# A change to a kernel

A Trainium2 kernel in raw Bass. Each change is traced through the code before it is run; then its result is given, and at the end why.

## The inputs

From the reference program:

~~~python
kernel_name = 'mk_conv_seq_d1_conv_nhwc64_3f3014'
_drawn_inputs = setup_inputs
def setup_inputs(seed: int = 0):
    np.random.seed(seed)
    _w = jnp.asarray
    def _rec_inputs():
        import jax
        import jax.numpy as jnp
        _gk = jax.random.key(seed)
        x = -8.161e-05 + 0.9999 * jax.random.normal(jax.random.fold_in(_gk, 1), (8, 512, 207, 64), jnp.float32)
        return x
    x = _rec_inputs()
    def _L0_conv_setup():
        import jax, jax.numpy as jnp
        import numpy as np
        from jax import lax
        _DEC_LO = np.array([-0.010597401784997278, 0.032883011666982945, 0.030841381835986965, -0.18703481171888114, -0.02798376941698385, 0.6308807679295904, 0.7148465705525415, 0.23037781330885523], dtype=np.float32)
        _DEC_HI = np.array([-0.23037781330885523, 0.7148465705525415, -0.6308807679295904, -0.02798376941698385, 0.18703481171888114, 0.030841381835986965, -0.032883011666982945, -0.010597401784997278], dtype=np.float32)
        _L = 8
        _LEVEL = 3
        _ANA_K = jnp.asarray(np.stack([_DEC_LO[::-1].copy(), _DEC_HI[::-1].copy()]))[:, None, :]
        _SYN_K = jnp.asarray(np.stack([_DEC_LO, _DEC_HI]))[None, :, :]
        def _dwt(sig):
            out = lax.conv_general_dilated(sig[:, None, :], _ANA_K, (2,), [(_L - 2, _L - 1)], dimension_numbers=('NCH', 'OIH', 'NCH'))
            return (out[:, 0], out[:, 1])
        def _idwt(ca, cd):
            lhs = jnp.stack([ca, cd], axis=1)
            out = lax.conv_general_dilated(lhs, _SYN_K, (1,), [(1, 1)], lhs_dilation=(2,), dimension_numbers=('NCH', 'OIH', 'NCH'))
            return out[:, 0]
        key = jax.random.key(seed)
        ks = jax.random.split(key, 4)
        B, T, N, D = (8, 512, 207, 64)
        x = jax.random.normal(ks[0], (B, T, N, D), dtype=jnp.float32)
        component_weights = jax.random.normal(ks[1], (_LEVEL + 1, 1, 1, D, 1), dtype=jnp.float32) * 0.2
        proj_w = jax.random.normal(ks[2], (D, D), dtype=jnp.float32) * (1.0 / np.sqrt(D).astype(np.float32))
        proj_b = jax.random.normal(ks[3], (D,), dtype=jnp.float32) * 0.01
        return {'x': x, 'component_weights': component_weights, 'proj_w': proj_w, 'proj_b': proj_b}
    _L0_conv_all = _L0_conv_setup()
    _L0_conv_in = {k: v for k, v in _L0_conv_all.items() if k in ('component_weights', 'proj_w', 'proj_b', )}
    del _L0_conv_all
    return {
        "x": x,
        "L0_conv_component_weights": _L0_conv_in["component_weights"],
        "L0_conv_proj_w": _L0_conv_in["proj_w"],
        "L0_conv_proj_b": _L0_conv_in["proj_b"],
    }
def setup_inputs(seed=0):
    import zlib
    import numpy as np
    out = dict(_drawn_inputs(seed))
    spreads = {}
    factors = {'L0_conv_proj_b': 4.73}
    for name, (base, spread) in spreads.items():
        noise = np.random.default_rng([zlib.crc32(name.encode()), seed]).standard_normal(out[name].shape)
        drawn = base * np.exp(spread * noise) if base else spread * noise
        out[name] = jnp.asarray(drawn.astype(out[name].dtype))
    for name, factor in factors.items():
        out[name] = (out[name] * factor).astype(out[name].dtype)
    return out
~~~

## The kernel

This version passes the check below. Parts that the changes do not touch are left out, as marked.

~~~python
import concourse.bass as bass
from concourse import mybir
from contextlib import ExitStack
import itertools
import numpy as np
BATCH, TIME, NODES, CHANNELS = 8, 512, 207, 64
LEVELS = 3
COMPONENTS = LEVELS + 1
PERIOD = 2 ** LEVELS
WINDOW = 128
WINDOWS = TIME // WINDOW
HALF = WINDOW // 2
STEP = HALF // PERIOD
CORE = [STEP, STEP, 2 * STEP, 4 * STEP]
HALO = [6, 6, 5, 3]
HALO_COLS = sum(HALO)
HALF_COLS = HALF + HALO_COLS
QUAD = 32
PART_WINDOWS = 2
PARTS = WINDOWS // PART_WINDOWS
PART_COLS = PART_WINDOWS * WINDOW + HALO_COLS
SEAM = PART_WINDOWS * WINDOW
TAIL_AT = PART_COLS + SEAM
PAIR_COLS = TAIL_AT + QUAD
PAIR = 2 * CHANNELS
PAIRS = 4
GROUP = PAIRS * PAIR
NODE_COLS = GROUP // 2
ORDER = [2, 3, 0, 1]
PLACE = [ORDER.index(w) for w in range(WINDOWS)]
UNITS = [(2, 3), (0, 1)]
LATE, EARLY = 0, 1
HIGH_AT, AGAIN_AT, LOW_AT, BIAS_AT = 0, HALO_COLS, 2 * HALO_COLS, 3 * HALO_COLS
BIAS_PARTS = 3
SLOTS = 4
SLOT_NODES = 18
SLOT_PAIRS = SLOT_NODES // 2
SLOT = SLOT_NODES * CHANNELS
SLOTS_ALL = BATCH * NODES // SLOT_NODES
TURNS = SLOTS_ALL // SLOTS
GROUPS = SLOTS * SLOT_PAIRS // PAIRS
COEF_SETS = 3
SETS = 3
TURN_USES = GROUPS // SETS
LOOP_SLOT = 144
DEC_LO = np.array([-0.010597401784997278, 0.032883011666982945, 0.030841381835986965, -0.18703481171888114,
                   -0.02798376941698385, 0.6308807679295904, 0.7148465705525415, 0.23037781330885523], np.float32)
DEC_HI = np.array([-0.23037781330885523, 0.7148465705525415, -0.6308807679295904, -0.02798376941698385,
# ... lines 49 to 68 left out
    cols = []
# ... lines 70 to 102 left out
    first = 0
# ... lines 104 to 109 left out
def wavelet_mix(nc, x, comp_w, w_t, bias, analysis_m, synthesis_m, edge_m, out):
    fp32 = mybir.dt.float32
    fp32r = mybir.dt.float32r
    ALU = mybir.AluOpType
    ACT = mybir.ActivationFunctionType
    ENG = mybir.EngineType
    def by_window(ap):
        return ap.rearrange("b (w p) n d -> b p w (n d)", p=WINDOW)
    x_view, out_view = by_window(x), by_window(out)
    with ExitStack() as ctx:
        def sb(name, shape, dtype=fp32):
            return ctx.enter_context(nc.sbuf_tensor(name, shape, dtype))
        def pb(name, shape):
            return ctx.enter_context(nc.psum_tensor(name, shape, fp32))
        def sem(name):
            return ctx.enter_context(nc.semaphore(name))
# ... lines 126 to 141 left out
        coefs_sb = sb("coefs_sb", [PAIR, COEF_SETS * PAIRS, PAIR_COLS])
        proj_hi = [[sb(f"proj_hi{w}_{i}", [WINDOW, GROUP], fp32r) for i in range(SETS)] for w in range(WINDOWS)]
        proj_lo = [[sb(f"proj_lo{w}_{i}", [WINDOW, GROUP], fp32r) for i in range(SETS)] for w in range(WINDOWS)]
        tail_sb = sb("tail_sb", [QUAD, GROUP])
        tail_lo = [sb(f"tail_lo{i}", [QUAD, GROUP], fp32r) for i in range(SETS)]
        stack_sb = sb("stack_sb", [2 * HALF, 2 * SETS, GROUP], fp32r)
        coefs_ps = pb("coefs_ps", [PAIR, PARTS, 512])
# ... lines 149 to 167 left out
        stored = [sem(f"stored{s}") for s in range(SLOTS)]
        half_analysed = sem("half_analysed")
        analysed = sem("analysed")
        scaled = sem("scaled")
        seamed = sem("seamed")
        projected = sem("projected")
        hi_copied = sem("hi_copied")
        lo_copied = sem("lo_copied")
        turned = sem("turned")
        tail_hi_copied = sem("tail_hi_copied")
        tail_lo_copied = sem("tail_lo_copied")
        edge_moved = {w: sem(f"edge_moved{w}") for w in (1, 2, 3)}
        edges_sent = [[sem(f"edges_sent{u}_{i}") for i in range(SETS)] for u in range(2)]
        half_synthesised = sem("half_synthesised")
        synthesised = sem("synthesised")
        summed = sem("summed")
        SLOT_DMAS = 2
        WARM_UP = 8
        LAST_NODES = PAIRS * 2
        FIRST_NODES = [0, 4, 10, SLOT_NODES]
        EDGE_SENDS = 4 * 16
        STACK_DMAS = 2 * BIAS_PARTS
        half_rows = [slice(0, HALF), slice(HALF, 2 * HALF)]
        node_rows = [slice(0, CHANNELS), slice(CHANNELS, 2 * CHANNELS)]
        def coefs_of(g, p):
            return coefs_sb[:, (g % COEF_SETS) * PAIRS + p, :]
        def own_cols(w):
            at = (w // PART_WINDOWS) * PART_COLS + (w % PART_WINDOWS) * WINDOW
            return slice(at, at + WINDOW)
        first_banks = [[coefs_ps[:, 0, :], coefs_ps[:, 1, :]], [proj_ps[0][:, 0, :], proj_ps[0][:, 1, :]],
                       [proj_ps[1][:, 0, :], proj_ps[1][:, 1, :]], [synth_ps[0][:, :], synth_ps[1][:, :]]]
        def proj_of(w):
            return proj_ps[PLACE[w] % 2]
        def stack_of(g, u):
            return stack_sb[:, u * SETS + g % SETS, :]
        def build_scale(engine, part):
# ... lines 204 to 213 left out
        def _(sp):
            def slot_views(k, view, first=0, last=SLOT_NODES):
                s = k % SLOTS
                node = k * SLOT_NODES + first
                end = k * SLOT_NODES + last
                parts = []
                while node < end:
                    b, n = node // NODES, node % NODES
                    count = min(end - node, NODES - n)
                    at = s * SLOT + (node - k * SLOT_NODES) * CHANNELS
                    parts.append((view[b, :, :, n * CHANNELS:(n + count) * CHANNELS],
                                  x_sb[:, :, at:at + count * CHANNELS]))
                    node += count
                return parts
            def halves(parts):
                if len(parts) == SLOT_DMAS:
                    return parts
                (dram, slot), = parts
                return [(dram[:, 0:2, :], slot[:, 0:2, :]), (dram[:, 2:4, :], slot[:, 2:4, :])]
            def load_slot(k):
                for dram, slot in halves(slot_views(k, x_view)):
                    sp.dma_start(slot, dram).then_inc(loaded[k % SLOTS], 16)
            def store_slot(k):
                for dram, slot in halves(slot_views(k, out_view)):
                    sp.dma_start(dram, slot).then_inc(stored[k % SLOTS], 16)
            for i in range(3):
                (dram, slot), = slot_views(0, x_view, FIRST_NODES[i], FIRST_NODES[i + 1])
                sp.dma_start(slot, dram).then_inc(first_loaded[i], 16)
            sp.wait_ge(consts_loaded, 16 * 2)
            load_slot(1)
            sp.wait_ge(rest_built, 2)
            sp.wait_ge(bias_split, 2)
            sp.wait_ge(stacks_cleared, 2)
            for half in range(2):
                for part in range(BIAS_PARTS):
                    row = half * HALF + BIAS_AT + part
                    each = bias_parts[:, part, :].bitcast(fp32).unsqueeze(1).to_broadcast([1, 2 * SETS, GROUP])
                    sp.dma_start(stack_sb[row:row + 1, :, :].bitcast(fp32), each).then_inc(stacks_set, 16)
            for k in range(2, SLOTS - 1):
                load_slot(k)
            for k in range(SLOTS_ALL):
                turn, s = k // SLOTS, k % SLOTS
                groups = turn * GROUPS + -(-(s + 1) * SLOT_PAIRS // PAIRS)
                ahead = k + SLOTS - 1
                if ahead < SLOTS_ALL:
                    if k > 0:
                        before = k - 1
                        sp.wait_ge(stored[before % SLOTS], (before // SLOTS + 1) * 16 * SLOT_DMAS)
                    load_slot(ahead)
                if k == SLOTS_ALL - 1:
                    break
                sp.wait_ge(summed, groups * WINDOWS)
                store_slot(k)
            last_k, groups = SLOTS_ALL - 1, TURNS * GROUPS
            (dram, slot), = slot_views(last_k, out_view, 0, SLOT_NODES - LAST_NODES)
            sp.wait_ge(summed, (groups - 1) * WINDOWS)
            sp.dma_start(dram, slot).then_inc(stored[SLOTS - 1], 16)
            (dram, slot), = slot_views(last_k, out_view, SLOT_NODES - LAST_NODES, SLOT_NODES)
            for done, first in ((2, 2), (4, 0)):
                sp.wait_ge(summed, (groups - 1) * WINDOWS + done)
                sp.dma_start(dram[:, first:first + 2, :], slot[:, first:first + 2, :]).then_inc(stored[SLOTS - 1], 16)
            for s in range(SLOTS - 1):
                sp.wait_ge(stored[s], TURNS * 16 * SLOT_DMAS)
            sp.wait_ge(stored[SLOTS - 1], (TURNS - 1) * 16 * SLOT_DMAS + 16 * 3)
        @block.gpsimd
        def _(pool):
            nc.gpsimd.memset(stack_sb[:, EARLY * SETS:(EARLY + 1) * SETS, :].bitcast(fp32), 0.0).then_inc(stacks_cleared, 1)
            pool.wait_ge(comp_loaded, 2 * 16)
            build_scale(nc.gpsimd, 0).then_inc(scale_built, 1)
            def add_seam(turn, g, p):
                done = (turn * GROUPS + g) * PAIRS + p
                coefs = coefs_of(g, p)
                halo, own = coefs[:, SEAM:SEAM + HALO_COLS], coefs[:, PART_COLS:PART_COLS + HALO_COLS]
                pool.wait_ge(scaled, done + 1)
                nc.gpsimd.tensor_tensor(own, halo, own, ALU.add).then_inc(seamed, 1)
            def split_tail(turn, g):
                pool.wait_ge(tail_hi_copied, turn * GROUPS + g + 1)
                nc.gpsimd.tensor_tensor(tail_lo[g % SETS][0:HALO_COLS, :], tail_sb[0:HALO_COLS, :],
                                        stack_of(g, LATE)[0:HALO_COLS, :].bitcast(fp32),
                                        ALU.subtract).then_inc(tail_lo_copied, 1)
            def await_edge(turn, g, w):
                pool.wait_ge(hi_copied, (turn * GROUPS + g) * WINDOWS + (PLACE[w] + 1))
                pool.wait_ge(lo_copied, (turn * GROUPS + g) * WINDOWS + (PLACE[w] + 1))
            def await_tail(turn, g):
                pool.wait_ge(tail_lo_copied, turn * GROUPS + g + 1)
            def send_edge(g, u, half, high, low):
                sent = edges_sent[u][g % SETS]
                for at, source in ((AGAIN_AT, high), (LOW_AT, low)):
                    rows = slice(half * HALF + at, half * HALF + at + HALO_COLS)
                    pool.dma_start(stack_of(g, u)[rows, :].bitcast(fp32),
                                   source[0:HALO_COLS, :].bitcast(fp32)).then_inc(sent, 16)
            def send_window(g, w, u, half):
                send_edge(g, u, half, proj_hi[w][g % SETS], proj_lo[w][g % SETS])
            def send_tail(g):
                send_edge(g, LATE, 0, stack_of(g, LATE), tail_lo[g % SETS])
            def turn_of(turn, first=False, last=False):
                for g in range(GROUPS):
                    def seam_ahead(p):
                        if g + 1 < GROUPS:
                            add_seam(turn, g + 1, p)
                        elif not last:
                            add_seam(turn + 1, 0, p)
                    behind = (turn, g - 1) if g > 0 else (turn - 1, GROUPS - 1)
                    if not (first and g == 0):
                        await_edge(*behind, 1)
                    seam_ahead(0)
                    if not (first and g == 0):
                        send_window(behind[1], 1, EARLY, 1)
                    await_edge(turn, g, 3)
                    seam_ahead(1)
                    send_window(g, 2, EARLY, 0)
                    send_window(g, 3, LATE, 1)
                    split_tail(turn, g)
                    await_tail(turn, g)
                    seam_ahead(2)
                    send_tail(g)
                    seam_ahead(3)
            for p in range(PAIRS):
                add_seam(0, 0, p)
            turn_of(0, first=True)
            with nc.Fori(1, TURNS - 1, engines=(ENG.Pool,), hint_back_edge=True) as turn:
                turn_of(turn)
            turn_of(TURNS - 1, last=True)
            await_edge(TURNS - 1, GROUPS - 1, 1)
            send_window(GROUPS - 1, 1, EARLY, 1)
        @block.tensor
        def _(pe):
            pe.wait_ge(warm_cleared, 1)
# ... lines 342 to 355 left out
            def analyse_first(turn, g, p, first):
                local = g * PAIRS + p
                slot = local // SLOT_PAIRS
                if first and slot == 0:
                    for i in range(3):
                        if 2 * local == FIRST_NODES[i]:
                            pe.wait_ge(first_loaded[i], 16)
                elif local % SLOT_PAIRS == 0:
                    before = 0 if slot == 0 else 16 * SLOT_DMAS
                    pe.wait_ge(loaded[slot], turn * (16 * SLOT_DMAS) + before)
                bank = None
                if first and g == 0:
                    bank = first_banks[p]
                else:
                    pe.wait_ge(scaled, (turn * GROUPS + g) * PAIRS + p)
                cols = pair_cols(g, p)
                analyse_half(0, 0, True, False, bank)(cols)
                analyse_half(2, 1, True, False, bank)(cols)
                analyse_half(1, 0, False, False, bank)(cols)
                analyse_half(3, 1, False, False, bank)(cols).then_inc(half_analysed, 1)
            def analyse_second(turn, g, p, first=False):
                pe.wait_ge(half_analysed, (turn * GROUPS + g) * PAIRS + (p + 1))
                bank = first_banks[p] if first and g == 0 else None
                cols = pair_cols(g, p)
                analyse_half(2, 0, False, False, bank)(cols)
                analyse_half(0, 1, False, False, bank)(cols)
                analyse_half(3, 0, False, True, bank)(cols)
                analyse_half(1, 1, False, True, bank)(cols).then_inc(analysed, 1)
            def project(turn, g, w, pairs, first):
                group = turn * GROUPS + g
                if pairs[0] == 0:
                    if w in UNITS[LATE]:
                        if not (first and g == 0):
                            pe.wait_ge(lo_copied, group * WINDOWS + (PLACE[w] - 1))
                    else:
                        pe.wait_ge(lo_copied, group * WINDOWS + (PLACE[w] - 1))
                        if w == ORDER[3]:
                            pe.wait_ge(turned, group + 1)
                for p in pairs:
                    if w == ORDER[0]:
                        pe.wait_ge(seamed, group * PAIRS + (p + 1))
                    for node in range(2):
                        out_cols = proj_of(w)[:, node, 0:NODE_COLS].rearrange("k (h p c) -> k h p c", h=2, p=PAIRS)
                        rows = node_rows[node]
                        mm = nc.tensor.matmul(out_cols[:, :, p, :], coefs_of(g, p)[rows, own_cols(w)],
                                              w_sb[rows, rows].rearrange("k (h c) -> k h c", h=2),
                                              start=True, stop=True, skip_group_check=True)
                if pairs[-1] == PAIRS - 1 and w != ORDER[1]:
                    mm.then_inc(projected, 1)
            def project_tail(g):
                at = (g % COEF_SETS) * PAIRS
                for node in range(2):
                    rows = node_rows[node]
                    mm = nc.tensor.matmul(proj_of(ORDER[1])[:, node, NODE_COLS:NODE_COLS + PAIRS * QUAD], w_sb[rows, :],
                                          coefs_sb[rows, at:at + PAIRS, TAIL_AT:TAIL_AT + QUAD],
                                          start=True, stop=True, skip_group_check=True)
                mm.then_inc(projected, 1)
# ... lines 413 to 418 left out
            def synthesise_first(turn, g, u, steps, first):
                group = turn * GROUPS + g
                if steps[0] == 0:
                    pe.wait_ge(lo_copied, group * WINDOWS + (2 * u + 2))
                    if not (first and g == 0 and u == 0):
                        pe.wait_ge(summed, group * WINDOWS + 2 * u)
                for step in steps:
                    weight, low, high = products(g, u)[step]
                    nc.tensor.matmul(synth_ps[0][:, :], weight[half_rows[0], :], low[half_rows[0], :],
                                     start=step == 0, stop=False, skip_group_check=True)
                    mm = nc.tensor.matmul(synth_ps[1][:, :], weight[half_rows[1], :], high[half_rows[1], :],
                                          start=step == 0, stop=False, skip_group_check=True)
                if steps[-1] == 2:
                    mm.then_inc(half_synthesised, 1)
            def synthesise_second(turn, g, u):
                group = turn * GROUPS + g
                pe.wait_ge(half_synthesised, group * 2 + (u + 1))
                for weight, low, high in products(g, u):
                    nc.tensor.matmul(synth_ps[1][:, :], weight[half_rows[0], :], high[half_rows[0], :],
                                     start=False, stop=False, skip_group_check=True)
                    nc.tensor.matmul(synth_ps[0][:, :], weight[half_rows[1], :], low[half_rows[1], :],
                                     start=False, stop=False, skip_group_check=True)
                if u == LATE:
                    pe.wait_ge(tail_hi_copied, group + 1)
                    pe.wait_ge(edge_moved[3], group + 1)
                else:
                    pe.wait_ge(edge_moved[2], group + 1)
                    pe.wait_ge(edge_moved[1], group + 1)
                pe.wait_ge(edges_sent[u][g % SETS], (turn * TURN_USES + (g // SETS + 1)) * EDGE_SENDS)
                stack = stack_of(g, u)
                nc.tensor.matmul(synth_ps[1][:, :], edge_all[half_rows[0], :], stack[half_rows[0], :],
                                 start=False, stop=True, skip_group_check=True)
                nc.tensor.matmul(synth_ps[0][:, :], edge_all[half_rows[1], :], stack[half_rows[1], :],
                                 start=False, stop=True, skip_group_check=True).then_inc(synthesised, 1)
            def turn_of(turn, first=False, last=False):
                for g in range(GROUPS):
                    start = first and g == 0
                    opening = first and g == 1
                    behind = (turn, g - 1) if g > 0 else (turn - 1, GROUPS - 1)
                    ahead = (turn, g + 1) if g + 1 < GROUPS else (turn + 1, 0)
                    early = first and g + 1 < GROUPS
                    def first_ahead(p):
                        if not (last and g + 1 == GROUPS):
                            analyse_first(*ahead, p, early)
                    def second_ahead(p):
                        if not (last and g + 1 == GROUPS):
                            analyse_second(*ahead, p)
                    first_ahead(0)
                    project(turn, g, 2, [0, 1, 2, 3], first)
                    second_ahead(0)
                    project(turn, g, 3, [0, 1, 2, 3], first)
                    project_tail(g)
                    first_ahead(1)
                    if opening:
                        pe.wait_ge(lo_built, 2)
                        pe.wait_ge(stacks_set, 16 * STACK_DMAS)
                    if not start:
                        synthesise_first(*behind, LATE, [0, 1, 2], opening)
                    second_ahead(1)
                    if not start:
                        synthesise_second(*behind, LATE)
                    first_ahead(2)
                    project(turn, g, 0, [0, 1, 2, 3], first)
                    second_ahead(2)
                    project(turn, g, 1, [0, 1, 2, 3], first)
                    if not start:
                        synthesise_first(*behind, EARLY, [0], False)
                    first_ahead(3)
                    if not start:
                        synthesise_first(*behind, EARLY, [1, 2], False)
                    second_ahead(3)
                    if not start:
                        synthesise_second(*behind, EARLY)
            for p in range(PAIRS):
                analyse_first(0, 0, p, True)
                analyse_second(0, 0, p, True)
            pe.wait_ge(w_loaded, 2 * 16)
            pe.wait_ge(scaled, PAIRS)
            turn_of(0, first=True)
            with nc.Fori(1, TURNS - 1, engines=(ENG.PE,), hint_back_edge=True, head_slot={ENG.PE: LOOP_SLOT}) as turn:
                turn_of(turn)
            turn_of(TURNS - 1, last=True)
            for u in (LATE, EARLY):
                synthesise_first(TURNS - 1, GROUPS - 1, u, [0, 1, 2], False)
                synthesise_second(TURNS - 1, GROUPS - 1, u)
        @block.scalar
        def _(act):
            act.dma_start(analysis_sb[:, :], analysis_m).then_inc(analysis_loaded, 16)
            for half in node_rows:
                act.dma_start(comp_sb[half, :], comp_w).then_inc(comp_loaded, 16)
            act.wait_ge(cleared, 1)
            for half in node_rows:
                act.dma_start(w_sb[half, half], w_t).then_inc(w_loaded, 16)
            act.dma_start(synthesis_sb[:, :], synthesis_m).then_inc(consts_loaded, 16)
            act.dma_start(edge_sb[:, :, :].rearrange("k v t -> k (v t)"), edge_m).then_inc(consts_loaded, 16)
            act.dma_start(bias_sb[:, :], bias).then_inc(bias_loaded, 16)
            act.wait_ge(consts_loaded, 16 * 2)
            nc.scalar.activation(synthesis_hi[:, :], synthesis_sb[:, :], ACT.Copy).then_inc(hi_built, 1)
            nc.scalar.activation(edge_hi[:, :, :], edge_sb[:, :, :], ACT.Copy).then_inc(hi_built, 1)
            act.wait_ge(bias_loaded, 16)
            nc.scalar.activation(bias_parts[:, 0, :], bias_sb[:, :], ACT.Copy).then_inc(bias_split, 1)
            act.wait_ge(rest_built, 1)
            nc.scalar.activation(bias_parts[:, 1, :], bias_rest[:, :], ACT.Copy).then_inc(bias_split, 1)
            def copy_high(turn, g, w, first):
                group = turn * GROUPS + g
                act.wait_ge(projected, group * WINDOWS + (PLACE[w] + 1))
                if not (first and g < SETS):
                    act.wait_ge(synthesised, group * 2 + ((1 if w == 3 else 2) - 2 * SETS))
                nc.scalar.activation(proj_hi[w][g % SETS][:, :].rearrange("k (n c) -> k n c", n=2),
                                     proj_of(w)[:, :, 0:NODE_COLS], ACT.Copy).then_inc(hi_copied, 1)
            def copy_tail_high(turn, g, first):
                group = turn * GROUPS + g
                act.wait_ge(turned, group + 1)
                if not (first and g < SETS):
                    act.wait_ge(synthesised, group * 2 + (1 - 2 * SETS))
                nc.scalar.activation(stack_of(g, LATE)[0:HALO_COLS, :], tail_sb[0:HALO_COLS, :],
                                     ACT.Copy).then_inc(tail_hi_copied, 1)
            def move_edge(turn, g, w, u, half, first):
                group = turn * GROUPS + g
                act.wait_ge(hi_copied, group * WINDOWS + (PLACE[w] + 1))
                if not (first and g < SETS):
                    act.wait_ge(synthesised, group * 2 + (u + 1 - 2 * SETS))
                rows = slice(half * HALF, half * HALF + HALO_COLS)
                nc.scalar.activation(stack_of(g, u)[rows, :], proj_hi[w][g % SETS][0:HALO_COLS, :].bitcast(fp32),
                                     ACT.Copy).then_inc(edge_moved[w], 1)
            def turn_of(turn, first=False):
                for g in range(GROUPS):
                    copy_high(turn, g, 2, first)
                    copy_high(turn, g, 3, first)
                    move_edge(turn, g, 2, EARLY, 0, first)
                    move_edge(turn, g, 3, LATE, 1, first)
                    copy_tail_high(turn, g, first)
                    copy_high(turn, g, 0, first)
                    copy_high(turn, g, 1, first)
                    move_edge(turn, g, 1, EARLY, 1, first)
            turn_of(0, first=True)
            with nc.Fori(1, TURNS, engines=(ENG.Activation,), hint_back_edge=True) as turn:
                turn_of(turn)
        @block.vector
        def _(dve):
            nc.vector.memset(warm_sb[:, :], 0.0).then_inc(warm_cleared, 1)
            nc.vector.memset(w_sb[:, :], 0.0).then_inc(cleared, 1)
            nc.vector.memset(coefs_sb[:, :, TAIL_AT + HALO_COLS:PAIR_COLS], 0.0)
            nc.vector.memset(stack_sb[:, LATE * SETS:(LATE + 1) * SETS, :].bitcast(fp32), 0.0).then_inc(stacks_cleared, 1)
            dve.wait_ge(comp_loaded, 2 * 16)
            build_scale(nc.vector, 1).then_inc(scale_built, 1)
            dve.wait_ge(scale_built, 2)
            def scale_pair(turn, g, p, first, opening=False):
                group = turn * GROUPS + g
                dve.wait_ge(analysed, group * PAIRS + (p + 1))
                if p == 0 and not (first and g < COEF_SETS):
                    dve.wait_ge(projected, (group - COEF_SETS + 1) * WINDOWS)
                coefs = coefs_of(g, p)[:, 0:PARTS * PART_COLS].rearrange("c (two k) -> c two k", two=PARTS)
                if opening and p == PAIRS - 1:
                    for part in range(PARTS):
                        last = nc.vector.tensor_tensor(coefs[:, part, :], first_banks[p][part][:, 0:PART_COLS],
                                                       scale_sb[:, part, :], ALU.mult)
                    last.then_inc(scaled, 1)
                else:
                    banks = proj_ps[p - 1] if opening and p > 0 else coefs_ps
                    nc.vector.tensor_tensor(coefs, banks[:, :, 0:PART_COLS], scale_sb[:, :, :],
                                            ALU.mult).then_inc(scaled, 1)
            def split_low(turn, g, w):
                dve.wait_ge(hi_copied, (turn * GROUPS + g) * WINDOWS + (PLACE[w] + 1))
                by_node = "k (n c) -> k n c"
                nc.vector.tensor_tensor(proj_lo[w][g % SETS][:, :].rearrange(by_node, n=2),
                                        proj_of(w)[:, :, 0:NODE_COLS],
                                        proj_hi[w][g % SETS][:, :].bitcast(fp32).rearrange(by_node, n=2),
                                        ALU.subtract).then_inc(lo_copied, 1)
            def turn_tail(turn, g, first):
                group = turn * GROUPS + g
                dve.wait_ge(projected, group * WINDOWS + 2)
                if not (first and g == 0):
                    dve.wait_ge(tail_lo_copied, group)
                for q in range(4):
                    cols = slice(q * PAIRS * QUAD, (q + 1) * PAIRS * QUAD)
                    last = nc.vector.transpose(tail_sb[:, cols],
                                               proj_of(ORDER[1])[q * QUAD:(q + 1) * QUAD, q // 2,
                                                                 NODE_COLS:NODE_COLS + PAIRS * QUAD])
                last.then_inc(turned, 1)
            def add_window(turn, g, w):
                group = turn * GROUPS + g
                dve.wait_ge(synthesised, group * 2 + (PLACE[w] // 2 + 1))
                cols = x_sb[:, w, g * GROUP:(g + 1) * GROUP].rearrange("t (p q c) -> t q p c", p=PAIRS, q=4)
                rec = synth_ps[PLACE[w] % 2][:, :].rearrange("t (q p c) -> t q p c", p=PAIRS, q=4)
                nc.vector.tensor_tensor(cols, rec, cols, ALU.add).then_inc(summed, 1)
            def turn_of(turn, first=False, last=False):
                for g in range(GROUPS):
                    behind = (turn, g - 1) if g > 0 else (turn - 1, GROUPS - 1)
                    ahead = (turn, g + 1) if g + 1 < GROUPS else (turn + 1, 0)
                    def scale_ahead(p):
                        if not (last and g + 1 == GROUPS):
                            scale_pair(*ahead, p, first)
                    def add_behind(w):
                        if not (first and g == 0):
                            add_window(*behind, w)
                    def add_before(w):
                        if not (first and g < 2):
                            add_window(*((turn, g - 2) if g > 1 else (turn - 1, GROUPS + g - 2)), w)
                    if not (first and g == 0):
                        split_low(*behind, 1)
                    add_before(0)
                    add_before(1)
                    scale_ahead(0)
                    split_low(turn, g, 2)
                    split_low(turn, g, 3)
                    scale_ahead(1)
                    turn_tail(turn, g, first)
                    add_behind(2)
                    add_behind(3)
                    scale_ahead(2)
                    split_low(turn, g, 0)
                    scale_ahead(3)
            scale_pair(0, 0, 0, True, opening=True)
            dve.wait_ge(hi_built, 2)
            nc.vector.tensor_tensor(synthesis_lo[:, :], synthesis_sb[:, :], synthesis_hi[:, :].bitcast(fp32),
                                    ALU.subtract).then_inc(lo_built, 1)
            nc.vector.tensor_tensor(edge_rest[:, :], edge_sb[:, 1, :], edge_hi[:, 1, :].bitcast(fp32),
                                    ALU.subtract).then_inc(rest_split, 1)
            dve.wait_ge(rest_split, 1)
            nc.vector.tensor_tensor(edge_all[:, :], edge_rest[:, :], edge_hi[:, 0, :].bitcast(fp32),
                                    ALU.add).then_inc(lo_built, 1)
            scale_pair(0, 0, 1, True, opening=True)
            dve.wait_ge(bias_split, 1)
            nc.vector.tensor_tensor(bias_rest[:, :], bias_sb[:, :], bias_parts[:, 0, :].bitcast(fp32),
                                    ALU.subtract).then_inc(rest_built, 1)
            scale_pair(0, 0, 2, True, opening=True)
            dve.wait_ge(bias_split, 2)
            nc.vector.tensor_tensor(bias_parts[:, 2, :], bias_rest[:, :], bias_parts[:, 1, :].bitcast(fp32),
                                    ALU.subtract).then_inc(rest_built, 1)
            scale_pair(0, 0, 3, True, opening=True)
            turn_of(0, first=True)
            with nc.Fori(1, TURNS - 1, engines=(ENG.DVE,), hint_back_edge=True) as turn:
                turn_of(turn)
            turn_of(TURNS - 1, last=True)
            split_low(TURNS - 1, GROUPS - 1, 1)
            for w in UNITS[EARLY]:
                add_window(TURNS - 1, GROUPS - 2, w)
            for w in ORDER:
                add_window(TURNS - 1, GROUPS - 1, w)
def kernel(x, L0_conv_component_weights, L0_conv_proj_w, L0_conv_proj_b):
    import concourse.bacc as bacc
    from concourse.bass_utils import run_bass_kernel_spmd
    analysis_m, synthesis_m, edge_m = constant_matrices()
    arrays = {
# ... lines 664 to 666 left out
        "bias": np.tile(np.asarray(L0_conv_proj_b).reshape(1, 2, 1, QUAD), (2, 1, PAIRS, 1)).reshape(1, GROUP),
# ... lines 668 to 672 left out
    args = [nc.dram_tensor(name, a.shape, mybir.dt.from_np(a.dtype), kind="ExternalInput").ap()
            for name, a in arrays.items()]
    out = nc.dram_tensor("out", (BATCH, TIME, NODES, CHANNELS), mybir.dt.float32, kind="ExternalOutput").ap()
# ... lines 676 to 679 left out
~~~

## The check

Each version is built for the chip and then run in the instruction-level simulator with its race detector on. The run must end, and the outputs must be finite and agree with the reference within bounds. A version can fail by a data race, a semaphore race, a deadlock, NaN or inf, wrong values, a read of memory that it has not written, or a refusal by the build. The simulator fills memory that was never written with NaN and refuses most reads of bytes that still belong to an earlier tile. The race detector takes semaphore waits and drains, with what follows from them, as order. Queue order serves between TensorE's matmuls and transposes, except in the row-tile case below; on another engine it does not order a compute instruction's write after an earlier compute instruction's read, whatever the distance. It also counts as data races, when nothing orders them, two engines on one PSUM bank and 32-partition quadrant, reads included; two matmuls from different row tiles of one tiling mode into one bank and quadrant; and two Pool instructions in which different Q7 cores both read or both write the same 16 partitions, the cores being counted from each operand's start partition. A wait on an engine's compute instruction covers its earlier compute instructions. Most reads of SBUF or PSUM bytes last written under another tensor's name are refused, padding included.

## Change 1, to the kernel above

~~~diff
--- before.py
+++ after.py
@@ -142,7 +142,8 @@
         coefs_sb = sb("coefs_sb", [PAIR, COEF_SETS * PAIRS, PAIR_COLS])
         proj_hi = [[sb(f"proj_hi{w}_{i}", [WINDOW, GROUP], fp32r) for i in range(SETS)] for w in range(WINDOWS)]
         proj_lo = [[sb(f"proj_lo{w}_{i}", [WINDOW, GROUP], fp32r) for i in range(SETS)] for w in range(WINDOWS)]
-        tail_sb = sb("tail_sb", [QUAD, GROUP])
+        tail_sb = sb("tail_sb", [4 * QUAD, PAIRS * QUAD])
+        tail_row = sb("tail_row", [QUAD, GROUP])
         tail_lo = [sb(f"tail_lo{i}", [QUAD, GROUP], fp32r) for i in range(SETS)]
         stack_sb = sb("stack_sb", [2 * HALF, 2 * SETS, GROUP], fp32r)
         coefs_ps = pb("coefs_ps", [PAIR, PARTS, 512])
@@ -174,6 +175,7 @@
         hi_copied = sem("hi_copied")
         lo_copied = sem("lo_copied")
         turned = sem("turned")
+        tail_moved = sem("tail_moved")
         tail_hi_copied = sem("tail_hi_copied")
         tail_lo_copied = sem("tail_lo_copied")
         edge_moved = {w: sem(f"edge_moved{w}") for w in (1, 2, 3)}
@@ -181,8 +183,10 @@
         half_synthesised = sem("half_synthesised")
         synthesised = sem("synthesised")
         summed = sem("summed")
-        SLOT_DMAS = 2
+        SLOT_DMAS = 4
+        TAIL_MOVES = 4
         WARM_UP = 8
+        QUIET = 4
         LAST_NODES = PAIRS * 2
         FIRST_NODES = [0, 4, 10, SLOT_NODES]
         EDGE_SENDS = 4 * 16
@@ -225,22 +229,35 @@
                                   x_sb[:, :, at:at + count * CHANNELS]))
                     node += count
                 return parts
-            def halves(parts):
-                if len(parts) == SLOT_DMAS:
-                    return parts
+            def pieces(parts):
+                if len(parts) == 2:
+                    return [(dram[:, w:w + 2, :], slot[:, w:w + 2, :]) for dram, slot in parts for w in (0, 2)]
                 (dram, slot), = parts
-                return [(dram[:, 0:2, :], slot[:, 0:2, :]), (dram[:, 2:4, :], slot[:, 2:4, :])]
-            def load_slot(k):
-                for dram, slot in halves(slot_views(k, x_view)):
+                return [(dram[:, w, :], slot[:, w, :]) for w in range(WINDOWS)]
+            def await_tick(turn, tick):
+                pair = (turn * GROUPS + 1) * PAIRS + tick + 1
+                if turn >= 0 and pair <= TURNS * GROUPS * PAIRS:
+                    sp.wait_ge(analysed, pair)
+            def first_tick(k, loading):
+                turn, s = k // SLOTS, k % SLOTS
+                at = s * 2 * SLOT_DMAS + 4 * PAIRS + 2 + (SLOT_DMAS if loading else 0)
+                return (turn, at) if s < 2 else (turn + 1, at - GROUPS * PAIRS + QUIET)
+            def load_slot(k, paced=True):
+                turn, tick = first_tick(k - SLOTS, True)
+                for i, (dram, slot) in enumerate(pieces(slot_views(k, x_view))):
+                    if paced:
+                        await_tick(turn, tick + i)
                     sp.dma_start(slot, dram).then_inc(loaded[k % SLOTS], 16)
             def store_slot(k):
-                for dram, slot in halves(slot_views(k, out_view)):
+                turn, tick = first_tick(k, False)
+                for i, (dram, slot) in enumerate(pieces(slot_views(k, out_view))):
+                    await_tick(turn, tick + i)
                     sp.dma_start(dram, slot).then_inc(stored[k % SLOTS], 16)
             for i in range(3):
                 (dram, slot), = slot_views(0, x_view, FIRST_NODES[i], FIRST_NODES[i + 1])
                 sp.dma_start(slot, dram).then_inc(first_loaded[i], 16)
             sp.wait_ge(consts_loaded, 16 * 2)
-            load_slot(1)
+            load_slot(1, False)
             sp.wait_ge(rest_built, 2)
             sp.wait_ge(bias_split, 2)
             sp.wait_ge(stacks_cleared, 2)
@@ -249,21 +266,16 @@
                     row = half * HALF + BIAS_AT + part
                     each = bias_parts[:, part, :].bitcast(fp32).unsqueeze(1).to_broadcast([1, 2 * SETS, GROUP])
                     sp.dma_start(stack_sb[row:row + 1, :, :].bitcast(fp32), each).then_inc(stacks_set, 16)
-            for k in range(2, SLOTS - 1):
+            for k in range(2, SLOTS):
                 load_slot(k)
-            for k in range(SLOTS_ALL):
+            for k in range(SLOTS_ALL - 1):
                 turn, s = k // SLOTS, k % SLOTS
                 groups = turn * GROUPS + -(-(s + 1) * SLOT_PAIRS // PAIRS)
-                ahead = k + SLOTS - 1
-                if ahead < SLOTS_ALL:
-                    if k > 0:
-                        before = k - 1
-                        sp.wait_ge(stored[before % SLOTS], (before // SLOTS + 1) * 16 * SLOT_DMAS)
-                    load_slot(ahead)
-                if k == SLOTS_ALL - 1:
-                    break
                 sp.wait_ge(summed, groups * WINDOWS)
                 store_slot(k)
+                if k + SLOTS < SLOTS_ALL:
+                    sp.wait_ge(stored[s], (turn + 1) * 16 * SLOT_DMAS)
+                    load_slot(k + SLOTS)
             last_k, groups = SLOTS_ALL - 1, TURNS * GROUPS
             (dram, slot), = slot_views(last_k, out_view, 0, SLOT_NODES - LAST_NODES)
             sp.wait_ge(summed, (groups - 1) * WINDOWS)
@@ -288,7 +300,7 @@
                 nc.gpsimd.tensor_tensor(own, halo, own, ALU.add).then_inc(seamed, 1)
             def split_tail(turn, g):
                 pool.wait_ge(tail_hi_copied, turn * GROUPS + g + 1)
-                nc.gpsimd.tensor_tensor(tail_lo[g % SETS][0:HALO_COLS, :], tail_sb[0:HALO_COLS, :],
+                nc.gpsimd.tensor_tensor(tail_lo[g % SETS][0:HALO_COLS, :], tail_row[0:HALO_COLS, :],
                                         stack_of(g, LATE)[0:HALO_COLS, :].bitcast(fp32),
                                         ALU.subtract).then_inc(tail_lo_copied, 1)
             def await_edge(turn, g, w):
@@ -306,36 +318,31 @@
                 send_edge(g, u, half, proj_hi[w][g % SETS], proj_lo[w][g % SETS])
             def send_tail(g):
                 send_edge(g, LATE, 0, stack_of(g, LATE), tail_lo[g % SETS])
-            def turn_of(turn, first=False, last=False):
+            def turn_of(turn, last=False):
                 for g in range(GROUPS):
                     def seam_ahead(p):
                         if g + 1 < GROUPS:
                             add_seam(turn, g + 1, p)
                         elif not last:
                             add_seam(turn + 1, 0, p)
-                    behind = (turn, g - 1) if g > 0 else (turn - 1, GROUPS - 1)
-                    if not (first and g == 0):
-                        await_edge(*behind, 1)
                     seam_ahead(0)
-                    if not (first and g == 0):
-                        send_window(behind[1], 1, EARLY, 1)
                     await_edge(turn, g, 3)
                     seam_ahead(1)
                     send_window(g, 2, EARLY, 0)
                     send_window(g, 3, LATE, 1)
+                    seam_ahead(2)
                     split_tail(turn, g)
                     await_tail(turn, g)
-                    seam_ahead(2)
+                    await_edge(turn, g, 1)
+                    seam_ahead(3)
                     send_tail(g)
-                    seam_ahead(3)
+                    send_window(g, 1, EARLY, 1)
             for p in range(PAIRS):
                 add_seam(0, 0, p)
-            turn_of(0, first=True)
+            turn_of(0)
             with nc.Fori(1, TURNS - 1, engines=(ENG.Pool,), hint_back_edge=True) as turn:
                 turn_of(turn)
             turn_of(TURNS - 1, last=True)
-            await_edge(TURNS - 1, GROUPS - 1, 1)
-            send_window(GROUPS - 1, 1, EARLY, 1)
         @block.tensor
         def _(pe):
             pe.wait_ge(warm_cleared, 1)
@@ -452,11 +459,12 @@
                                  start=False, stop=True, skip_group_check=True).then_inc(synthesised, 1)
             def turn_of(turn, first=False, last=False):
                 for g in range(GROUPS):
-                    start = first and g == 0
-                    opening = first and g == 1
-                    behind = (turn, g - 1) if g > 0 else (turn - 1, GROUPS - 1)
                     ahead = (turn, g + 1) if g + 1 < GROUPS else (turn + 1, 0)
                     early = first and g + 1 < GROUPS
+                    behind = (turn, g - 1) if g > 0 else (turn - 1, GROUPS - 1)
+                    twice = (turn, g - 2) if g > 1 else (turn - 1, GROUPS + g - 2)
+                    with_late, with_early = not (first and g < 1), not (first and g < 2)
+                    opening = first and g == 1
                     def first_ahead(p):
                         if not (last and g + 1 == GROUPS):
                             analyse_first(*ahead, p, early)
@@ -464,43 +472,49 @@
                         if not (last and g + 1 == GROUPS):
                             analyse_second(*ahead, p)
                     first_ahead(0)
-                    project(turn, g, 2, [0, 1, 2, 3], first)
+                    project(turn, g, 2, [2, 3], first)
                     second_ahead(0)
                     project(turn, g, 3, [0, 1, 2, 3], first)
                     project_tail(g)
+                    if with_early:
+                        synthesise_first(*twice, EARLY, [0], False)
                     first_ahead(1)
+                    if with_early:
+                        synthesise_first(*twice, EARLY, [1, 2], False)
+                    second_ahead(1)
+                    if with_early:
+                        synthesise_second(*twice, EARLY)
+                    project(turn, g, 0, [0, 1], first)
+                    first_ahead(2)
+                    project(turn, g, 0, [2, 3], first)
+                    second_ahead(2)
+                    project(turn, g, 1, [0, 1, 2, 3], first)
                     if opening:
                         pe.wait_ge(lo_built, 2)
                         pe.wait_ge(stacks_set, 16 * STACK_DMAS)
-                    if not start:
-                        synthesise_first(*behind, LATE, [0, 1, 2], opening)
-                    second_ahead(1)
-                    if not start:
+                    if with_late:
+                        synthesise_first(*behind, LATE, [0], opening)
+                    first_ahead(3)
+                    if with_late:
+                        synthesise_first(*behind, LATE, [1, 2], opening)
+                    second_ahead(3)
+                    if with_late:
                         synthesise_second(*behind, LATE)
-                    first_ahead(2)
-                    project(turn, g, 0, [0, 1, 2, 3], first)
-                    second_ahead(2)
-                    project(turn, g, 1, [0, 1, 2, 3], first)
-                    if not start:
-                        synthesise_first(*behind, EARLY, [0], False)
-                    first_ahead(3)
-                    if not start:
-                        synthesise_first(*behind, EARLY, [1, 2], False)
-                    second_ahead(3)
-                    if not start:
-                        synthesise_second(*behind, EARLY)
+                    if not (last and g + 1 == GROUPS):
+                        project(*ahead, 2, [0, 1], False)
             for p in range(PAIRS):
                 analyse_first(0, 0, p, True)
                 analyse_second(0, 0, p, True)
             pe.wait_ge(w_loaded, 2 * 16)
             pe.wait_ge(scaled, PAIRS)
+            project(0, 0, 2, [0, 1], True)
             turn_of(0, first=True)
             with nc.Fori(1, TURNS - 1, engines=(ENG.PE,), hint_back_edge=True, head_slot={ENG.PE: LOOP_SLOT}) as turn:
                 turn_of(turn)
             turn_of(TURNS - 1, last=True)
-            for u in (LATE, EARLY):
-                synthesise_first(TURNS - 1, GROUPS - 1, u, [0, 1, 2], False)
-                synthesise_second(TURNS - 1, GROUPS - 1, u)
+            for g, u in ((GROUPS - 2, EARLY), (GROUPS - 1, LATE), (GROUPS - 1, EARLY)):
+                synthesise_first(TURNS - 1, g, u, [0, 1, 2], False)
+                synthesise_second(TURNS - 1, g, u)
         @block.scalar
         def _(act):
             act.dma_start(analysis_sb[:, :], analysis_m).then_inc(analysis_loaded, 16)
@@ -526,12 +540,22 @@
                     act.wait_ge(synthesised, group * 2 + ((1 if w == 3 else 2) - 2 * SETS))
                 nc.scalar.activation(proj_hi[w][g % SETS][:, :].rearrange("k (n c) -> k n c", n=2),
                                      proj_of(w)[:, :, 0:NODE_COLS], ACT.Copy).then_inc(hi_copied, 1)
+            def move_tail(turn, g, first):
+                group = turn * GROUPS + g
+                act.wait_ge(turned, group + 1)
+                if not (first and g == 0):
+                    act.wait_ge(tail_hi_copied, group)
+                    act.wait_ge(tail_lo_copied, group)
+                for q in range(4):
+                    cols = slice(q * PAIRS * QUAD, (q + 1) * PAIRS * QUAD)
+                    nc.scalar.activation(tail_row[0:HALO_COLS, cols], tail_sb[q * QUAD:q * QUAD + HALO_COLS, :],
+                                         ACT.Copy).then_inc(tail_moved, 1)
             def copy_tail_high(turn, g, first):
                 group = turn * GROUPS + g
-                act.wait_ge(turned, group + 1)
+                act.wait_ge(tail_moved, (group + 1) * TAIL_MOVES)
                 if not (first and g < SETS):
                     act.wait_ge(synthesised, group * 2 + (1 - 2 * SETS))
-                nc.scalar.activation(stack_of(g, LATE)[0:HALO_COLS, :], tail_sb[0:HALO_COLS, :],
+                nc.scalar.activation(stack_of(g, LATE)[0:HALO_COLS, :], tail_row[0:HALO_COLS, :],
                                      ACT.Copy).then_inc(tail_hi_copied, 1)
             def move_edge(turn, g, w, u, half, first):
                 group = turn * GROUPS + g
@@ -546,8 +570,9 @@
                     copy_high(turn, g, 2, first)
                     copy_high(turn, g, 3, first)
                     move_edge(turn, g, 2, EARLY, 0, first)
+                    move_tail(turn, g, first)
+                    copy_tail_high(turn, g, first)
                     move_edge(turn, g, 3, LATE, 1, first)
-                    copy_tail_high(turn, g, first)
                     copy_high(turn, g, 0, first)
                     copy_high(turn, g, 1, first)
                     move_edge(turn, g, 1, EARLY, 1, first)
@@ -589,12 +614,11 @@
                 group = turn * GROUPS + g
                 dve.wait_ge(projected, group * WINDOWS + 2)
                 if not (first and g == 0):
-                    dve.wait_ge(tail_lo_copied, group)
-                for q in range(4):
-                    cols = slice(q * PAIRS * QUAD, (q + 1) * PAIRS * QUAD)
-                    last = nc.vector.transpose(tail_sb[:, cols],
-                                               proj_of(ORDER[1])[q * QUAD:(q + 1) * QUAD, q // 2,
-                                                                 NODE_COLS:NODE_COLS + PAIRS * QUAD])
+                    dve.wait_ge(tail_moved, group * TAIL_MOVES)
+                for node in range(2):
+                    rows = node_rows[node]
+                    last = nc.vector.transpose(tail_sb[rows, :],
+                                               proj_of(ORDER[1])[rows, node, NODE_COLS:NODE_COLS + PAIRS * QUAD])
                 last.then_inc(turned, 1)
             def add_window(turn, g, w):
                 group = turn * GROUPS + g
@@ -604,30 +628,25 @@
                 nc.vector.tensor_tensor(cols, rec, cols, ALU.add).then_inc(summed, 1)
             def turn_of(turn, first=False, last=False):
                 for g in range(GROUPS):
-                    behind = (turn, g - 1) if g > 0 else (turn - 1, GROUPS - 1)
                     ahead = (turn, g + 1) if g + 1 < GROUPS else (turn + 1, 0)
                     def scale_ahead(p):
                         if not (last and g + 1 == GROUPS):
                             scale_pair(*ahead, p, first)
-                    def add_behind(w):
-                        if not (first and g == 0):
-                            add_window(*behind, w)
-                    def add_before(w):
+                    def add_twice_behind(w):
                         if not (first and g < 2):
                             add_window(*((turn, g - 2) if g > 1 else (turn - 1, GROUPS + g - 2)), w)
-                    if not (first and g == 0):
-                        split_low(*behind, 1)
-                    add_before(0)
-                    add_before(1)
+                    add_twice_behind(2)
+                    add_twice_behind(3)
                     scale_ahead(0)
                     split_low(turn, g, 2)
                     split_low(turn, g, 3)
+                    turn_tail(turn, g, first)
                     scale_ahead(1)
-                    turn_tail(turn, g, first)
-                    add_behind(2)
-                    add_behind(3)
+                    add_twice_behind(0)
+                    add_twice_behind(1)
                     scale_ahead(2)
                     split_low(turn, g, 0)
+                    split_low(turn, g, 1)
                     scale_ahead(3)
             scale_pair(0, 0, 0, True, opening=True)
             dve.wait_ge(hi_built, 2)
@@ -651,11 +670,9 @@
             with nc.Fori(1, TURNS - 1, engines=(ENG.DVE,), hint_back_edge=True) as turn:
                 turn_of(turn)
             turn_of(TURNS - 1, last=True)
-            split_low(TURNS - 1, GROUPS - 1, 1)
-            for w in UNITS[EARLY]:
-                add_window(TURNS - 1, GROUPS - 2, w)
-            for w in ORDER:
-                add_window(TURNS - 1, GROUPS - 1, w)
+            for g in (GROUPS - 2, GROUPS - 1):
+                for w in ORDER:
+                    add_window(TURNS - 1, g, w)
 def kernel(x, L0_conv_component_weights, L0_conv_proj_w, L0_conv_proj_b):
     import concourse.bacc as bacc
     from concourse.bass_utils import run_bass_kernel_spmd
~~~

### Trace

1. Hunks in order.
- `tail_sb` becomes [128, 128]; new `tail_row` [32, 512].
- New semaphore `tail_moved`.
- `SLOT_DMAS` 2→4; new `TAIL_MOVES`, `QUIET`.
- SP: `pieces` gives 4 DMAs per slot; `await_tick` paces them on `analysed`.
- SP loop: slots 1..3 preloaded; store k, wait `stored[s]`, load k+4.
- Pool: `split_tail` reads `tail_row`; window 1 is sent within its own group.
- PE: EARLY synthesis of g-2 comes early, LATE of g-1 late; window 2 projection split [0,1] / [2,3]; the epilogue runs (G-2,EARLY), (G-1,LATE), (G-1,EARLY).
- ACT: `move_tail` copies `tail_sb` to `tail_row`; `copy_tail_high` waits on `tail_moved`.
- DVE: two 64-partition transposes; all adds run two groups behind; `split_low(…,1)` in its own group.

Constants: GROUPS = 36/4 = 9, SLOTS_ALL = 1656/18 = 92, TURNS = 23, 207 groups, 36 pairs a turn. PLACE: w0→2, w1→3, w2→0, w3→1. `analyse_half`, `products`, `pair_cols` and the shapes of `proj_ps` and `synth_ps` are left out.

2. PE epilogue. In the last `turn_of`, g = 8 (group 206) runs `synthesise_*(*twice, EARLY)` for 204 and `synthesise_*(*behind, LATE)` for 205. The epilogue adds E205, L206, E206. The global order is L0, E0, L1, E1, …: iteration 1 has L0, iteration 2 has E0 then L1. `synthesised` and `half_synthesised` keep the numbering `group*2 + u + 1`, with totals of 414.

3. `summed` order. DVE iteration g adds windows 2, 3, 0, 1 of g-2, so the order stays ORDER per group. `synthesise_first` waits `summed >= group*4 + 2u`. E(g-2) needs 4(g-2)+2, given by the first two adds of DVE iteration g, which need L(g-2) from PE iteration g-1. L(g-1) needs 4(g-1), given by `add_twice_behind(0/1)`, which need E(g-2), earlier in the PE iteration. Both `synth_ps` banks are read out before each `start=True`. The DVE epilogue adds 205 and 206 in ORDER, interleaving with E205, L206, E206 without a cycle.

4. PE/DVE cycle, iteration g?
- `first_ahead(0)` needs `scaled >= 4(g+1)`, from the last scale of DVE iteration g-1.
- `project(g,3)` needs `lo_copied >= 4g`, from `split_low(g-1,1)`, in DVE iteration g-1.
- `synthesise_first(E,[0])` needs the adds at the head of DVE iteration g.
- `first_ahead(1)` needs `scale_ahead(0)`, which needs `second_ahead(0)`.
- `first_ahead(2)` needs `scale_ahead(1)`, behind `split_low(2,3)` and `turn_tail`, which need only projections already issued.
- `first_ahead(3)` needs `scale_ahead(2)`, behind adds 0 and 1, which need `synthesise_second(E)`, already issued.
- `project(*ahead,2,[0,1])` needs `lo_copied >= 4(g+1)-1`, that is `split_low(g,0)`, and `seamed` for pairs 0 and 1 of g+1.

The bank of window 2 was last used by window 0, and that wait frees it. `projected` fires on `pairs[-1] == 3` only, so it still counts 4 per group. The prologue call has `first=True`, g = 0 and skips the wait. At (0,0) `ahead` is group 1 with `first=False`, waiting for 3, which is reachable.

5. Pool. `seam_ahead(2)` needs `scale_ahead(2)`, which needs E(g-2); its `edges_sent` came from Pool iteration g-2. `seam_ahead(3)` needs `scale_ahead(3)`, which needs PE `second_ahead(3)`, after `synthesise_first(L(g-1))`, which has no Pool dependence. `synthesise_second(L(g-1))` needs sends of iteration g-1. Each stack still gets 4 DMAs per use, equal to EDGE_SENDS. Stack reuse: `send_window(g,…)` overwrites the stack read by synthesis of g-3. `hi_copied` for w2 follows `synthesised >= 2g-4`, which is E(g-3), and the sends follow `await_edge(g,3)`, so that read is ordered. `proj_hi[1]` reuse waits for E(g-3), which itself waited on `edges_sent`.

6. ACT cycle? `copy_high(g,2)` needs E(g-3), issued in PE iteration g-1. `move_tail` needs `turned >= g+1` and `tail_lo_copied >= g` from Pool iteration g-1, which needs DVE `scale_ahead(2)` of iteration g-1. All lie behind. DVE `split_low(g,0)` needs `copy_high(g,0)`, after `move_tail`, and `turn_tail` precedes it on DVE.

7. Tail buffers. `tail_sb`: written by DVE after `tail_moved >= 4g`, read by ACT after `turned`. `tail_row`: written after `tail_hi_copied >= g` and `tail_lo_copied >= g`, covering both earlier readers; rows 0:20 of all 512 columns are written before any read. The ACT read waits `tail_moved >= 4(g+1)`; Pool's read follows `tail_hi_copied`. ACT sources start at partitions 0, 32, 64, 96 with 20 rows. Values: old `tail_sb[:, q*128…]` was the transpose of quadrant q of node q//2. The Trainium skill, VectorE: DVE Perf Modes, states that DVE transposes independent 32×32 blocks, so a [64,128] transpose puts the same blocks in quadrant q, and `move_tail` returns them to columns q*128. The layout matches.

8. PSUM bank pairs. `turn_tail` reads the banks of window 3 after `split_low(g,3)`, which waited on `hi_copied`, so ACT's read is complete. PE's next write there, `project(g,1)`, waits on `turned` and on `lo_copied >= 4g+2`. `project(g,3)` of the next group waits `lo_copied >= 4(g+1)`. Between `synthesise_first` steps each bank keeps one row tile, and `half_synthesised` separates the swap.

9. SP semaphores. `pieces` always yields 4 DMAs, so 64 per slot. PE's `loaded` wait: slot 0 in turn t needs 64t, other slots 64(t+1), matching the loads k = 4t+s. Waits are full totals, and the next load of a slot follows `summed` and the store, so no later increment can fill the count. Finals: slot 3 has 22·64 + 48.

10. SP pacing deadlock? `await_tick(turn, tick)` waits `analysed >= 36·turn + 5 + tick`. Preloads: `first_tick(-2)` gives turn -1, s = 2, at = 38, returning (0, 6), pairs 11..14; slot 2 is first needed at pair 19. Slot 3: (0, 14), pairs 19..22, needed at pair 28. But the `stacks_set` DMAs precede these, so the `opening` wait is met. Within turn t (pairs relative to 36t):
- s = 0: store ticks 18..21, pairs 23..26; load pairs 27..30, needed at 37. `summed >= 12` comes in iteration 4, analysing pairs 21..24.
- s = 1: store pairs 31..34, load 35..38; pair 37 needs slot 0, already loaded. Needed at 46. `summed` for 5 groups comes in iteration 6.
- s = 2: at = 34, tick 2 of the next turn, pairs 43..46; load 47..50, needed at 55. Pair 46 needs slot 1, loaded earlier.
- s = 3: store 51..54, load 55..58; pair 55 needs slot 2, issued just before. Needed at 64. `summed` for group 8 comes in iteration 10, pairs 45..48.

11. Last turn, t = 22. k = 89: store pairs 823..826 ≤ 828, reachable. k = 90: turn 23 gives pairs above 828, skipped by the guard. k = 87: load of 91 at pairs 811..814, needed at 820. No wait is unreachable. Pacing waits on a single-engine counter are unambiguous.

12. `x_sb` reuse. The load of k+4 follows `stored[s]`, which follows `summed` for every group touching the slot; those adds follow the analyses of the same columns through the projection and synthesis chain. Analysis of a group spanning slots (pairs 8..11) waits at `local % 9 == 0` as its pair arrives.

13. Weighing. No cycle, uncovered overwrite or count mismatch was found. The riskiest new accesses are ACT's rewrite of `tail_row`, closed by `act.wait_ge(tail_hi_copied, group)` and `act.wait_ge(tail_lo_copied, group)`, and the paced loads, closed by the margins of step 10. SBUF growth is about 0.5 KiB per partition, and the total cannot be formed. The forecast is a pass, with residual risk in the 64-partition transpose and in space.

Verdict before the run: it passes the check (chance of passing: 77 in 100).

### Result

The version passed the check. It also gave the right result on a Trainium2 chip.

## Why change 1 passed

A near version failed with a data race:

~~~text
PsumBankConflict: PSUM bank conflict (core 0): Activation READ(proj_ps1) and the earlier DVE READ(proj_ps1) both use PSUM bank 4, partitions 0-31, and nothing orders them: the earlier instruction is DVE instruction #29 and engine Activation is only synchronized with DVE instructions through #26.
Prior Instruction I-6841 : DVE StreamTranspose wait:S[projected]>=2 out=[dt.float32@tail_sb_set:[[128, 64], [1, 128]]] in=[dt.float32@proj_ps1_set+256:[[1024, 64], [1, 128]]] 
[cut]
~~~

From that version to this one:

~~~diff
--- before.py
+++ after.py
@@ -640,6 +640,6 @@
                     scale_ahead(0)
                     split_low(turn, g, 2)
+                    split_low(turn, g, 3)
                     turn_tail(turn, g, first)
-                    split_low(turn, g, 3)
                     scale_ahead(1)
                     add_twice_behind(0)
~~~

The weakest place is the bank pair of window 3, `proj_ps[1]`, which this change reads from two engines. `copy_high(turn, g, 3, first)` on ScalarE and `turn_tail` on VectorE both start on `projected >= group * WINDOWS + 2`. `turn_tail` has no wait on `hi_copied` of its own.

The order comes from `split_low(turn, g, 3)` standing before `turn_tail(turn, g, first)`. Its `dve.wait_ge(hi_copied, …)` needs 4g + 2, the completion of ScalarE's copy of window 3, so the transposes issue after that read. The earlier kernel was protected by the same order.

The near version puts `turn_tail` first. VectorE has then seen only `hi_copied >= 4g + 1`, the copy of window 2. The message names the transpose, I-6841, waiting on `projected>=2` (group 0) and reading `proj_ps1_set+256`, against a ScalarE read of bank 4, partitions 0-31. That read is `copy_high` of window 3: on ScalarE only the copies of windows 3 and 1 read `proj_ps[1]`, and the copy of window 1 follows the `turned` wait in `move_tail`.

The columns differ, 256:384 against 0:256, and both accesses are reads. The Trainium skill, PSUM — Partial Sum Buffer, states that two engines on one bank and quadrant collide even for reads of disjoint columns, and the message agrees. The near version on a chip: not run.

The trace in hindsight. Step 8 decided it: the transposes follow `split_low(g,3)` and its `hi_copied` wait. Step 13 ranked `tail_row` above this access.

Step 4, "need only projections already issued", is false: `split_low` waits on `hi_copied`, whose `copy_high` waits for `synthesised >= 2g-4` (window 2) and `2g-5` (window 3); `turn_tail` waits for `tail_moved >= 4g`.

Step 5, "has no Pool dependence", is false: its `summed >= 4(g-1)` follows E(g-2), which waits on `edges_sent` from Pool iteration g-2. Neither error hides a cycle.

The counts of steps 9 to 11 recount correctly. Steps 8 and 12 leaned on left-out `proj_ps`, `synth_ps`, `products` and `pair_cols`. The build and the chip run settle the doubts about space and the 64-partition transpose.

To carry over. When a VectorE read of PSUM is moved within its queue, check whether its order against a ScalarE read of the same bank and quadrant came from a neighbour's wait, as `turn_tail` takes it from `split_low(turn, g, 3)`. Disjoint columns and read-only access do not exempt the pair.
